# A change to a kernel

A Trainium2 kernel in raw Bass. Each change is traced through the code before it is run; then its result is given, and at the end why.

## The inputs

The reference program's inputs, by name, type and shape:

~~~text
x: float32 [8, 64, 512]
ctx_1024: float32 [8, 1601, 512]
mask_SxS2_ik0: int32 [64, 1601]
L0_xattn_Wq: float32 [512, 512]
L0_xattn_Wk: float32 [512, 512]
L0_xattn_Wv: float32 [512, 512]
L0_xattn_gru_wih: float32 [1536, 512]
L0_xattn_gru_whh: float32 [1536, 512]
L0_xattn_gru_bih: float32 [1536]
L0_xattn_gru_bhh: float32 [1536]
L0_xattn_slot_norm_w: float32 [512]
L0_xattn_input_norm_w: float32 [512]
L0_attn_ln_w: float32 [512]
L0_attn_ln_b: float32 [512]
L0_attn_A_log: float32 [512, 16]
L0_attn_B_mat: float32 [512, 16]
L0_attn_C_mat: float32 [512, 16]
L0_attn_D_vec: float32 [512]
L0_attn_out_w: float32 [512, 512]
L0_attn_out_b: float32 [512]
L0_attn_ln2_w: float32 [512]
L0_attn_ln2_b: float32 [512]
L0_attn_ffn1_w: float32 [2048, 512]
L0_attn_ffn1_b: float32 [2048]
L0_attn_ffn2_w: float32 [512, 2048]
L0_attn_ffn2_b: float32 [512]
L0_ffn_conv_w: float32 [512, 512, 3]
L0_ffn_conv_b: float32 [512]
L0_ffn_wqkv: float32 [1536, 512]
L0_ffn_bqkv: float32 [1536]
L0_ffn_wo: float32 [512, 512]
L0_ffn_bo: float32 [512]
L0_ffn_ln1_g: float32 [512]
L0_ffn_ln1_b: float32 [512]
L0_ffn_gate_w: float32 [512, 8]
L0_ffn_gate_b: float32 [8]
L0_ffn_w1: float32 [8, 512, 2048]
L0_ffn_b1: float32 [8, 2048]
L0_ffn_w2: float32 [8, 2048, 512]
L0_ffn_b2: float32 [8, 512]
L0_ffn_ln2_g: float32 [512]
L0_ffn_ln2_b: float32 [512]
L1_xattn_Wq: float32 [512, 512]
L1_xattn_bq: float32 [512]
L1_xattn_Wk: float32 [512, 512]
L1_xattn_bk: float32 [512]
L1_xattn_Wv: float32 [512, 512]
L1_xattn_bv: float32 [512]
L1_xattn_Wo: float32 [512, 512]
L1_xattn_bo: float32 [512]
L1_attn_Wq: float32 [512, 512]
L1_attn_bq: float32 [512]
L1_attn_Wk: float32 [512, 512]
L1_attn_bk: float32 [512]
L1_attn_Wv: float32 [512, 512]
L1_attn_bv: float32 [512]
L1_attn_Wo: float32 [512, 512]
L1_attn_bo: float32 [512]
L1_ffn_router_w: float32 [512, 8]
L1_ffn_w1: float32 [8, 512, 2048]
L1_ffn_w2: float32 [8, 2048, 512]
~~~

## The kernel

This version passes the check below. Parts that the changes do not touch are left out, as marked.

~~~python
import numpy as np
import concourse.bass as bass
from concourse import mybir
from contextlib import ExitStack, contextmanager
FP32, BF16, I32 = mybir.dt.float32, mybir.dt.bfloat16, mybir.dt.int32
FP32R = mybir.dt.float32r
ALU, ACT, AX = mybir.AluOpType, mybir.ActivationFunctionType, mybir.AxisListType
B, S, D = 8, 64, 512
T = B * S
P = 128
KC = D // P
M = 1601
MT = -(-M // P)
# ... lines 14 to 18 left out
E_, F = 8, 2048
# ... lines 20 to 22 left out
RING = 4
# ... lines 24 to 36 left out
VAT, _n = {}, 0
for _k, _w in VECS:
    VAT[_k] = _n
    _n += _w
NVEC = _n
# ... lines 42 to 47 left out
SQ = ["ident", "ones_d", "ones", "blockmask", "causal", "earlier", "rot"]
class Marks:
    def __init__(self):
        self.at, self.per = {}, {}
class Steps:
# ... lines 53 to 55 left out
    def load(self, key, name=None, by=16):
        self.count[key] = self.count.get(key, 0) + by
        if name:
            self.new.at[name] = (key, self.count[key], self.inside)
        return self.sems[key], by
    def step(self, name=None, by=1):
        return self.load(self.own_key, name, by)
    def same(self, name, other=None):
        self.new.at[name] = self.new.at[other] if other else (self.own_key, self.count[self.own_key], self.inside)
    def done(self, name, back=0):
        key, n, loop = self.marks.at.get(name, (self.own_key, 1, None))
        per, reps = self.marks.per.get((loop, key), (0, 1))
        if loop is None:
            return self.sems[key], n
        if loop == self.inside:
            assert n - per * back >= 0, (name, n, per)
            return self.sems[key], n - per * back + self.i * per
        return self.sems[key], n + per * (reps - 1)
    def last(self, *names, back=0):
        last = {}
        for name in names:
            key, n, _ = self.marks.at.get(name, (self.own_key, 1, None))
            if n >= last.get(key, (0, None))[0]:
                last[key] = n, name
        return [self.done(name, back) for _, name in last.values()]
    def ahead(self, name, key, loop):
        self.new.at[name] = (key, self.count[key], loop)
    def own(self):
        n = self.count.get(self.own_key, 0)
        if self.inside is not None:
            n = n + self.i * self.marks.per.get((self.inside, self.own_key), (0, 1))[0]
        return self.sems[self.own_key], n
    @contextmanager
    def loop(self, eng, name, reps):
        before = dict(self.count)
        with eng.Fori(0, reps) as i:
            self.i, self.inside = i, name
            yield i
        self.i, self.inside = None, None
        for key, n in list(self.count.items()):
            per = n - before.get(key, 0)
            if per:
# ... lines 98 to 104 stand in the diff
def build(nc, marks, new, t, stages=(1, 2, 3, 4, 5, 6)):
    ctx = ExitStack()
    with ctx:
        address = {}
# ... lines 109 to 113 left out
        X = sb("X", [P, KC, T])
        TS = [sb(f"T{k}", [P, KC, T]) for k in range(6)]
        ring = [sb(f"ring{s}", [P, KC, D]) for s in range(RING)]
        RA, RB, RC = (sb(n, [P, MT * D]) for n in ("RA", "RB", "RC"))
# ... lines 118 to 126 left out
        C = {n: sq[:, k, :] for k, n in enumerate(SQ)}
        vec = sb("vec", [P, NVEC])
        rows = sb("rows", [P, NROW])
        gw = sb("gw", [P, 2, KC, E_])
# ... lines 131 to 134 left out
        rstd = sb("rstd", [P, T])
# ... lines 136 to 142 left out
        ring_part = [part(f"W_part{s}", f"ring{s}") for s in range(RING)]
        WH = [part("W_high0", "RB", 2), part("W_high1", "RC", 2), part("W_high2", "RA", 2)]
        XH, XL = part("X_high", "T4"), part("X_low", "T5")
# ... lines 146 to 149 left out
        assert address["T5"] == address["T4"] + 4 * KC * T and address["T1"] == address["T0"] + 4 * KC * T
        GH = [part("G_high0", "RA", 0), part("G_high1", "RA", 1)]
        SLH, SLL = part("state_high", "RA", 2), part("state_low", "T1")
        SNH, SNL = part("update_high", "T5"), part("update_low", "PTs")
# ... lines 154 to 159 stand in the diff
        def v(name, c=0):
            k = VAT[name] + c
            return vec[:, k:k + 1]
        def row(name, n):
# ... lines 164 to 166 left out
        def bank(k, n=512):
            return PS[:, k, 0:n]
        EXPERT = ["a0", "a1", "b0", "a2", "b1", "a3", "b2", "b3"]
# ... lines 170 to 183 left out
        if 6 in stages:
            order += [("s6.moe", None)]
        slot, before, place = {}, {}, 0
        last = [None] * RING
# ... lines 188 to 197 stand in the diff
                last[place % RING] = name
                place += 1
        before_wk_high = before.get("s4.wo")
        if 4 in stages:
# ... lines 202 to 204 left out
        def wt(name):
            return ring[slot[name]]
# ... lines 207 to 216 left out
        bank_reader = {}
        def linear_pe(pe, at, tag, terms, banks, outs, after=(), chunks=None):
# ... lines 219 to 236 left out
        def linear_out(act, at, tag, banks, outs, op):
            for n, oc in enumerate(outs):
                act.wait_ge(*at.done(f"{tag}.{oc}"))
                op(bank(banks[n % len(banks)]), oc).then_inc(*at.step(f"{tag}.{oc}.out"))
# ... lines 241 to 247 stand in the diff
            for c in range(KC):
                pe.wait_ge(*at.done(f"{tag}.square.{c}"))
                mm = pe.matmul(bank(6), C["ones_d"], squared[:, c, :], start=(c == 0), stop=(c == KC - 1))
            mm.then_inc(*at.step(f"{tag}.var"))
            bank_reader[6] = f"{tag}.root"
        def token_sums(pe, at, done, x, ready, cols):
            for c in range(KC):
                if c < len(ready):
                    pe.wait_ge(*at.done(ready[c]))
# ... lines 257 to 264 left out
        def spread_pe(pe, at, done, ready, x, k0):
            pe.wait_ge(*at.done(ready))
            for u in range(NTG):
                r = slice(u * HD, (u + 1) * HD)
                mm = pe.matmul(PS[:, k0 + u, 3 * P:4 * P], C["ident"][r, u * HD:u * HD + 1].broadcast_to([HD, P]), x[r, :], start=True, stop=True)
            mm.then_inc(*at.step(done))
        def norm_mean(pe, at, tag, x, after, k0=0):
            if bank_reader.get(6):
                pe.wait_ge(*at.done(bank_reader[6]))
            token_sums(pe, at, f"{tag}.mean", x, after, slice(0, P))
            for k in range(k0, k0 + NTG):
                if k != 6 and bank_reader.get(k):
                    pe.wait_ge(*at.done(bank_reader[k]))
            spread_pe(pe, at, f"{tag}.mean.all", f"{tag}.mean.out", MEAN, k0)
        def norm_squares(pe, at, tag, squared):
# ... lines 280 to 287 stand in the diff
            norm_squares(pe, at, tag, TS[5])
            norm_scale(pe, at, tag)
        def norm_root(act, at, tag, eps):
            act.wait_ge(*at.done(f"{tag}.var"))
            act.activation(RSTD, PS[:, 6, P:2 * P], ACT.Sqrt, bias=v(eps)).then_inc(*at.step(f"{tag}.root"))
        def norm_act(act, at, tag, eps, xc):
            act.activation(unread[:, :], C["ident"][:, 0:1], ACT.Sqrt).then_inc(*at.step())
            for c in range(KC):
# ... lines 296 to 309 stand in the diff
                    op = dve.scalar_tensor_tensor(out=by_group(y[:, c, :]), in0=by_group(xc[:, c, :]), scalar=v(w, c), in1=spread(k0),
                                                    op0=ALU.mult, op1=ALU.mult)
                else:
                    op = dve.tensor_tensor(by_group(y[:, c, :]), by_group(xc[:, c, :]), spread(k0), ALU.mult)
                op.then_inc(*at.step(f"{tag}.done.{c}"))
                if b:
# ... lines 316 to 321 stand in the diff
            pe.matmul(ps, a, xl, start=False, stop=False)
            return pe.matmul(ps, b, xh, start=False, stop=stop)
        SL, SN, UP, RG, ZG = TS[0], TS[1], TS[2], TS[3], TS[4]
# ... lines 325 to 334 left out
        GRU = [("whh0", "r", 0, True, False), ("whh2", "gh", 4, True, True), ("wih0", "r", 0, False, True),
# ... lines 336 to 407 left out
        def s1_pe(pe, at):
# ... lines 409 to 444 left out
            for it in range(3):
# ... lines 446 to 514 left out
                def recurrent(k):
                    w, tag, banks, first, last = GRU[k]
                    xh, xl, ready = (SLH, SLL, "state") if w[:3] == "whh" else (SNH, SNL, "update")
# ... lines 518 to 561 left out
        def s1_act(act, at):
# ... lines 563 to 565 left out
            def merged_out(j, kcs):
                g = GATES[j]
                for kc in kcs:
# ... lines 569 to 571 left out
                    act.activation(SPARE[j][kc], bank(MBANK[j][kc]).rearrange("p (c k) -> p c k", c=KC), ACT.Copy,
                                   scale=v("in_w", kc)).then_inc(*at.step(f"s1.m{g}.{kc}.out"))
# ... lines 574 to 585 left out
            def root(b):
# ... lines 587 to 598 left out
            for it in range(3):
# ... lines 600 to 632 left out
                def high(k):
                    w = f"{L}.{GRU[k][0]}"
                    act.wait_ge(*at.done(w))
                    if k >= 2:
                        act.wait_ge(*at.done(f"{L}.{GRU[k - 2][0]}.used"))
                    act.activation(GH[k % 2][:, :, :], wt(w)[:, :, :], ACT.Copy).then_inc(*at.step(w + ".high"))
# ... lines 639 to 714 left out
        def s1_dve(dve, at):
# ... lines 716 to 741 left out
            for it in range(3):
# ... lines 743 to 792 left out
                def low(k):
# ... lines 794 to 839 left out
                for c in range(KC):
                    dve.wait_ge(*at.own())
                    dve.wait_ge(*at.done(f"{L}.gx.{c}"))
                    dve.tensor_tensor(UP[:, c, :], UP[:, c, :], bank(c), ALU.add).then_inc(*at.step(f"{L}.pre.{c}"))
                    at.same(f"{L}.gx.{c}.out", f"{L}.pre.{c}")
                low(5)
                for c in range(KC):
                    dve.wait_ge(*at.done(f"{L}.n.{c}"))
                    dve.tensor_tensor(RG[:, c, :], SL[:, c, :], UP[:, c, :], ALU.subtract).then_inc(*at.step())
                for c in range(KC):
                    dve.wait_ge(*at.done(f"{L}.z.{c}.out"))
                    dve.wait_ge(*at.own())
                    dve.tensor_tensor(RG[:, c, :], RG[:, c, :], ZG[:, c, :], ALU.mult).then_inc(*at.step())
                dve.wait_ge(*at.done(f"{L}.z.3"))
                dve.wait_ge(*at.own())
                for c in range(KC):
                    dve.tensor_tensor(SL[:, c, :], UP[:, c, :], RG[:, c, :], ALU.add).then_inc(*at.step(f"{L}.sl.{c}"))
                at.same(f"{L}.sl")
            dve.wait_ge(*at.own())
            for c in range(KC):
                dve.tensor_tensor(X[:, c, :], X[:, c, :], SL[:, c, :], ALU.add).then_inc(*at.step(f"x1.{c}"))
# ... lines 861 to 874 stand in the diff
                at.same(w(k) + ".used", f"{tag}.h{s}.3")
# ... lines 876 to 883 stand in the diff
                        mm = triple(pe, bank(4 + oc), high_at(k), w(k), c, oc, HH[s % 2][:, c, :], HL[s % 2][:, c, :],
# ... lines 885 to 890 stand in the diff
                    at.same(f"{tag}.Y{s}", f"{tag}.y3")
# ... lines 892 to 952 stand in the diff
        def FFN(k):
            return f"s2.ffn{1 if EXPERT[k][0] == 'a' else 2}_{EXPERT[k][1]}"
        def s2_pool(pool, at):
            pool.wait_ge(*at.done("s2.decay"))
            pool.tensor_tensor(pw[:, 0], abc[:, 1], abc[:, 2], ALU.mult).then_inc(*at.step())
# ... lines 958 to 967 stand in the diff
                    pe.wait_ge(*at.done(bank_reader[c]))
                y = bank(c).rearrange("p (b s) -> p b s", b=B)
                for j in range(S):
# ... lines 971 to 974 left out
                        mm.then_inc(*at.step(f"s2.lags.{c}.{j // LAGS}"))
                bank_reader[c] = "s2.silu"
            linear_pe(pe, at, "s2.out", [("s2.out", Y2)], (0, 1, 2, 3), range(KC), ["s2.silu"])
# ... lines 978 to 991 stand in the diff
                n = pe_from[c] * S
                act.activation(Y2[:, c, n:T], bank(c)[:, n:T], ACT.Silu).then_inc(*at.step())
# ... lines 994 to 1009 stand in the diff
                for c, b0, b1 in dve_shares:
# ... lines 1011 to 1027 stand in the diff
                dve.scalar_tensor_tensor(out=X[:, c, :], in0=bank(4 + c), scalar=v("ffn2_b", c), in1=X[:, c, :],
                                             op0=ALU.add, op1=ALU.add).then_inc(*at.step(f"s2.ffn.y{c}.out"))
            at.same("x2", "s2.ffn.y3.out")
        KBD = [RB4[0], RB4[1]]
        PT = RC4[1]
        probs = [x.rearrange("p c (h k) -> p (c h) k", k=P) for x in (RC4[0], RA4[0])]
# ... lines 1034 to 1038 left out
        def attn_pool(pool, at, tag, K, ready):
# ... lines 1040 to 1042 left out
            for due in at.last(*ready):
                pool.wait_ge(*due)
# ... lines 1045 to 1146 left out
        def values_pe(pe, at, tag, w, x, banks):
            for tt in range(T // P):
# ... lines 1149 to 1155 left out
                mm.then_inc(*at.step(f"{tag}.{tt}"))
                bank_reader[k] = f"{tag}.{tt}.out"
            at.same(w + ".used", f"{tag}.3")
        def values_dve(dve, at, tag, V, bias, banks):
            for tt in range(T // P):
                dve.wait_ge(*at.done(f"{tag}.{tt}"))
# ... lines 1162 to 1191 stand in the diff
                dve.tensor_tensor(ga, ps, row("gate_b", E_).unsqueeze(1).broadcast_to([P, 4, E_]), ALU.add).then_inc(*at.step(f"{tag}.logits.out"))
            else:
                dve.tensor_copy(ga, ps).then_inc(*at.step(f"{tag}.logits.out"))
            dve.wait_ge(*at.own())
            dve.tensor_reduce(gst[:, 0:4], ga, AX.X, ALU.max).then_inc(*at.step())
            dve.wait_ge(*at.own())
            dve.tensor_tensor(ga, ga, bc(gst[:, 0:4]), ALU.subtract).then_inc(*at.step(f"{tag}.sub"))
            dve.wait_ge(*at.done(f"{tag}.exp"))
            dve.tensor_reduce(gst[:, 4:8], ga, AX.X, ALU.add).then_inc(*at.step())
            dve.wait_ge(*at.own())
            dve.reciprocal(gst[:, 4:8], gst[:, 4:8]).then_inc(*at.step())
            dve.wait_ge(*at.own())
            dve.tensor_tensor(ga, ga, bc(gst[:, 4:8]), ALU.mult).then_inc(*at.step(f"{tag}.probs"))
        def s3_pool(pool, at):
            if 2 in stages:
                pool.wait_ge(*at.done("x2"))
# ... lines 1208 to 1215 stand in the diff
                pe.wait_ge(*due)
            for oc in range(KC):
                if bank_reader.get(oc):
# ... lines 1219 to 1230 left out
            linear_pe(pe, at, "s3.q", [("s3.wq", X3)], (4, 5, 6, 7), range(KC), cv)
            linear_pe(pe, at, "s3.k", [("s3.wk", X3)], (0, 1, 2, 3), range(KC))
            values_pe(pe, at, "s3.v", "s3.wv", X3, (4, 5, 6, 7))
# ... lines 1234 to 1257 stand in the diff
            linear_out(act, at, "s3.cv", (0, 1, 2, 3), range(KC), lambda ps, c: act.activation(X3[:, c, :], ps, ACT.Identity, bias=v("conv_b", c)))
# ... lines 1259 to 1274 stand in the diff
            dve.wait_ge(*at.own())
            dve.tensor_copy(XPAD[:, :, :, 1:S + 1].rearrange("p c b s -> p (c b) s"),
# ... lines 1277 to 1304 stand in the diff
            dve.wait_ge(*at.own())
            norm_dve(dve, at, "s3.ln2", X3, acc, w="ln2_g", b="ln2b3", xc=X3)
            dve.wait_ge(*at.own())
            for c in range(KC):
                dve.tensor_tensor(X[:, c, :], X[:, c, :], acc[:, c, :], ALU.add).then_inc(*at.step(f"x3.{c}"))
# ... lines 1310 to 1326 left out
        SCALE = HD ** -0.5
# ... lines 1328 to 1479 left out
        def s4_act(act, at):
# ... lines 1481 to 1506 left out
            def turn_out(b, s):
                to, of = turn_wait(act, at, b, s)
# ... lines 1509 to 1520 left out
        def s4_dve(dve, at):
# ... lines 1522 to 1534 left out
            def maxima(b, g, h, q):
# ... lines 1536 to 1540 left out
                dve.tensor_tensor_reduce(out=prob[2 * a + q][:, cols].rearrange("p (j m) -> p j m", m=MB),
                                         in0=PS[:, 2 * q:2 * q + 2, 0:MB], in1=maskneg[:, cols].rearrange("p (j m) -> p j m", m=MB),
                                         scale=-SCALE, scalar=least4[a][q][:, 0:1] if h else 3e38, op0=ALU.add, op1=ALU.min,
# ... lines 1544 to 1559 left out
            def turn_out(b, s):
                to, of = turn_wait(dve, at, b, s)
# ... lines 1562 to 1802 left out
        def _(sync):
            at = Steps(sems, "out_stored", marks, new)
            for dst, src in ((X[:, :, :], t["x"]), (sq[:, :, :], t["squares"]), (vec[:, :], t["vecs"])):
                sync.dma_start(dst, src).then_inc(*at.load("x_loaded", "x"))
            for name, tile in order:
                if tile == "made":
                    for dst, src in ((rows[:, :], t["rows"]), (gw[:, :, :, :], t["gates"]), (misc[:, 256:448].rearrange("p (a b) -> p a b", a=3), t["abc"])):
                        sync.dma_start(dst, src).then_inc(*at.load("consts_loaded", "consts"))
                    at.same("abc", "consts")
                    continue
                if tile is not None:
                    if before[name]:
                        sync.wait_ge(*at.done(before[name] + ".used"))
                    if before[name] == "s1.0.G":
                        sync.wait_ge(*at.done("s1.G.stored"))
                    source = t["tiles"][tile] if isinstance(tile, int) else scratch[("s1.G", "s1.m0", "s1.m1", "s1.m2").index(tile)]
                    if not isinstance(tile, int):
                        sync.wait_ge(*at.done(f"{tile}.stored"))
# ... lines 1821 to 1834 stand in the diff
                        sync.dma_start(wt6(n), t["experts6"][0, n]).then_inc(*at.load(home6[n][1]))
                        at.ahead(f"s6.w{n}", home6[n][1], "s6.loop")
                    with at.loop(sync, "s6.loop", E_ // 2 - 1) as i:
                        for n in range(AHEAD6, 2 * AHEAD6):
                            sync.wait_ge(*at.done(f"s6.w{n - AHEAD6}.used"))
                            sync.dma_start(wt6(n), t["experts6"][i, n]).then_inc(*at.load(home6[n % AHEAD6][1], f"s6.w{n}"))
                        for n in range(AHEAD6):
                            sync.wait_ge(*at.done(f"s6.w{n + AHEAD6}.used"))
                            sync.dma_start(wt6(n), t["experts6"][i + 1, n]).then_inc(*at.load(home6[n][1]))
                    for n in range(AHEAD6, 2 * AHEAD6):
                        sync.wait_ge(*at.done(f"s6.w{n - AHEAD6}.used"))
                        sync.dma_start(wt6(n), t["experts6"][E_ // 2 - 1, n]).then_inc(*at.load(home6[n % AHEAD6][1]))
            sync.wait_ge(*at.done(f"x{max(stages)}"))
            sync.dma_start(t["out"], X[:, :, :]).then_inc(*at.load("out_stored", "stored"))
            sync.wait_ge(sems["out_stored"], 16)
        @block.gpsimd
        def _(pool):
            at = Steps(sems, "pool_done", marks, new)
# ... lines 1853 to 1878 left out
            at = Steps(sems, "vector_done", marks, new)
            dve.wait_ge(*at.done("x"))
            dve.tensor_copy(idb[:, :], C["ident"]).then_inc(*at.step("idb", AHEAD))
# ... lines 1882 to 1887 left out
def layout(i):
# ... lines 1889 to 1904 left out
    src = dict(slot_w=g + "slot_norm_w", in_w=g + "input_norm_w", bih=g + "gru_bih", bhh=g + "gru_bhh", ln_w=a0 + "ln_w",
               ln_b=a0 + "ln_b", D=a0 + "D_vec", out_b=a0 + "out_b", ln2_w=a0 + "ln2_w", ln2_b=a0 + "ln2_b",
               ffn1_b=a0 + "ffn1_b", ffn2_b=a0 + "ffn2_b", conv_b=f0 + "conv_b", bqkv=f0 + "bqkv", bo3=f0 + "bo",
               ln1_g=f0 + "ln1_g", ln1_b=f0 + "ln1_b", ln2_g=f0 + "ln2_g", ln2b3=f0 + "ln2_b", b1=f0 + "b1", b2=f0 + "b2",
# ... lines 1909 to 1915 left out
    gates = np.stack([f(f0 + "gate_w").reshape(KC, P, E_), f("L1_ffn_router_w").reshape(KC, P, E_)]).transpose(2, 0, 1, 3)
# ... lines 1917 to 1953 left out
~~~

## The check

Each version is built for the chip and then run in the instruction-level simulator with its race detector on. The run must end, and the outputs must be finite and agree with the reference within bounds. A version can fail by a data race, a semaphore race, a deadlock, NaN or inf, wrong values, a read of memory that it has not written, or a refusal by the build. The simulator fills memory that was never written with NaN and refuses most reads of bytes that still belong to an earlier tile.

## Change 1, to the kernel above

~~~diff
--- before.py
+++ after.py
@@ -98,7 +98,7 @@
                 self.new.per[name, key] = (per, reps)
                 self.count[key] = n + per * (reps - 1)
 def sem_names():
-    return (["tensor_done", "scalar_done", "vector_done", "pool_done", "x_loaded", "consts_loaded", "G_stored", "merged_stored0", "merged_stored1", "merged_stored2", "mask_loaded", "out_stored"]
+    return (["tensor_done", "scalar_done", "vector_done", "pool_done", "x_loaded", "consts_loaded", "G_stored", "merged_stored0", "merged_stored1", "merged_stored2", "mask_loaded", "out_stored", "gates_stored", "gates_spread"]
             + [f"weights_loaded{s}" for s in range(RING)]
             + [f"spare_loaded{s}" for s in range(4)]
             + [f"ctxT_loaded{u}{h}" for u in (0, 1) for h in (0, 1)] + [f"ctxN_loaded{u}{h}" for u in (0, 1) for h in (0, 1)])
@@ -154,6 +154,7 @@
         SQ1 = nc.alloc_sbuf_tensor_at("squares1", [P, KC, T], FP32, offset=address["PTs"])
         unused3 = nc.alloc_sbuf_tensor_at("unused", [P, 3, D], BF16, offset=address["maskneg"])
         unused = [unused3[:, k, :] for k in range(3)]
+        gates_out = nc.dram_tensor("gates_of_tokens", (E_, T), FP32).ap()
         scratch = [nc.dram_tensor(f"merged{k}", (P, KC, D), FP32).ap() for k in range(4)]
         QB = PR[:, 1, 0:KC * P].rearrange("p (c k) -> p c k", c=KC)
         PS = ctx.enter_context(nc.psum_tensor("PS", [P, 8, 512], FP32))
@@ -188,10 +189,11 @@
         for name, tile in order:
             if tile is None:
                 place = -(-place // RING) * RING
-                before[name] = [x for x in last if x]
-                for k, x in enumerate(EXPERT if name == "s3.moe" else ()):
-                    slot[f"{name}.{x}"] = k % RING
-                    last[k % RING] = f"{name}.{x}"
+                for k in range(len(EXPERT) * E_ if name == "s3.moe" else 0):
+                    tag = f"{name}{k // 8}.{EXPERT[k % 8]}"
+                    slot[tag] = k % RING
+                    before[tag] = last[k % RING]
+                    last[k % RING] = tag
             else:
                 slot[name] = place % RING
                 before[name] = last[place % RING]
@@ -241,7 +243,7 @@
         def chunk_steps(name, suffix=""):
             return [f"{name}{c}{suffix}" for c in range(KC)]
         NTG = T // P
-        MEAN, RSTD = rstd[:, 0:P], rstd[:, P:2 * P]
+        MEAN, RSTD, RSTD2 = (rstd[:, k * P:(k + 1) * P] for k in range(3))
         def norm_var(pe, at, tag, squared):
             if bank_reader.get(6):
                 pe.wait_ge(*at.done(bank_reader[6]))
@@ -280,8 +282,7 @@
             token_sums(pe, at, f"{tag}.var", squared, [f"{tag}.square.{c}" for c in range(KC)], slice(P, 2 * P))
             bank_reader[6] = f"{tag}.root"
         def norm_scale(pe, at, tag, k0=0):
-            pe.wait_ge(*at.done(f"{tag}.centred.{KC - 1}"))
-            spread_pe(pe, at, f"{tag}.scale", f"{tag}.inverse", RSTD, k0)
+            spread_pe(pe, at, f"{tag}.scale", f"{tag}.inverse", RSTD2 if tag == "s2.ln1" else RSTD, k0)
             bank_reader.update({k0 + u: f"{tag}.done" for u in range(NTG)})
         def norm_pe(pe, at, tag, x, after):
             norm_mean(pe, at, tag, x, after)
@@ -296,14 +297,16 @@
                 act.wait_ge(*at.done(f"{tag}.centred.{c}"))
                 act.activation(TS[5][:, c, :], xc[:, c, :], ACT.Square).then_inc(*at.step(f"{tag}.square.{c}"))
             norm_root(act, at, tag, eps)
-        def norm_dve(dve, at, tag, x, y, w=None, b=None, xc=None, k0=0):
+        def norm_centre(dve, at, tag, x, xc, k0=0):
             dve.wait_ge(*at.done(f"{tag}.mean"))
             dve.tensor_copy(MEAN, PS[:, 6, 0:P]).then_inc(*at.step(f"{tag}.mean.out"))
             dve.wait_ge(*at.done(f"{tag}.mean.all"))
             for c in range(KC):
                 dve.tensor_tensor(by_group(xc[:, c, :]), by_group(x[:, c, :]), spread(k0), ALU.subtract).then_inc(*at.step(f"{tag}.centred.{c}"))
+        def norm_inverse(dve, at, tag):
             dve.wait_ge(*at.done(f"{tag}.root"))
             dve.reciprocal(RSTD, RSTD).then_inc(*at.step(f"{tag}.inverse"))
+        def norm_apply(dve, at, tag, xc, y, w=None, b=None, k0=0):
             dve.wait_ge(*at.done(f"{tag}.scale"))
             for c in range(KC):
                 if w:
@@ -316,6 +319,10 @@
                     dve.wait_ge(*at.own())
                     dve.tensor_scalar(y[:, c, :], y[:, c, :], v(b, c), None, ALU.add).then_inc(*at.step(f"{tag}.done.{c}"))
             at.same(f"{tag}.done")
+        def norm_dve(dve, at, tag, x, y, w=None, b=None, xc=None, k0=0):
+            norm_centre(dve, at, tag, x, xc, k0)
+            norm_inverse(dve, at, tag)
+            norm_apply(dve, at, tag, xc, y, w, b, k0)
         def triple(pe, ps, high, w, c, oc, xh, xl, start, stop):
             a, b = high[:, c, oc * P:(oc + 1) * P], ring_part[slot[w]][:, c, oc * P:(oc + 1) * P]
             pe.matmul(ps, a, xh, start=start, stop=False)
@@ -861,14 +868,14 @@
             at.same("x1")
         def high_at(k):
             return WH[2] if k == 0 else WH[k % 2]
-        def expert_pe(pe, at, tag, w, inloop):
+        def expert_pe(pe, at, tag, w, ahead=None, between=None):
             def hidden(s, k):
                 pe.wait_ge(*at.done(w(k) + ".low"))
                 for oc in range(KC):
                     if s:
                         pe.wait_ge(*at.done(f"{tag}.h{s - 1}.{oc}.out"))
-                    elif inloop:
-                        pe.wait_ge(*at.done(f"{tag}.h3.{oc}.out", back=1))
+                    elif ahead:
+                        pe.wait_ge(*at.done(f"{ahead}.h3.{oc}.out"))
                     for c in range(KC):
                         mm = triple(pe, bank(oc), high_at(k), w(k), c, oc, XH[:, c, :], XL[:, c, :], c == 0, c == KC - 1)
                     mm.then_inc(*at.step(f"{tag}.h{s}.{oc}"))
@@ -876,8 +883,8 @@
             def output(s, k):
                 pe.wait_ge(*at.done(w(k) + ".low"))
                 for oc in range(KC):
-                    if s == 0 and inloop:
-                        pe.wait_ge(*at.done(f"{tag}.y{oc}.out", back=1))
+                    if s == 0 and bank_reader.get(4 + oc):
+                        pe.wait_ge(*at.done(bank_reader[4 + oc]))
                     for c in range(KC):
                         if oc == 0:
                             pe.wait_ge(*at.done(f"{tag}.h{s}.{c}.low"))
@@ -885,6 +892,7 @@
                                     s == 0 and c == 0, s == FS - 1 and c == KC - 1)
                     if s == FS - 1:
                         mm.then_inc(*at.step(f"{tag}.y{oc}"))
+                        bank_reader[4 + oc] = f"{tag}.y{oc}.out"
                 if s < FS - 1:
                     mm.then_inc(*at.step(f"{tag}.Y{s}"))
                 else:
@@ -892,61 +900,60 @@
                 at.same(w(k) + ".used", f"{tag}.Y{s}")
             for k, x in enumerate(EXPERT):
                 (hidden if x[0] == "a" else output)(int(x[1]), k)
-        def first_high_act(act, at, w):
-            act.wait_ge(*at.done(w(0)))
-            act.activation(high_at(0)[:, :, :], wt(w(0))[:, :, :], ACT.Copy).then_inc(*at.step(w(0) + ".high"))
-        def expert_act(act, at, tag, w, func, bias, raw, inloop):
-            def high(k):
-                act.wait_ge(*at.done(w(k)))
-                if k >= 3:
-                    act.wait_ge(*at.done(w(k - 2) + ".used"))
-                elif inloop:
-                    act.wait_ge(*at.done(w((0, 7, 6)[k]) + ".used", back=1))
-                act.activation(high_at(k)[:, :, :], wt(w(k))[:, :, :], ACT.Copy).then_inc(*at.step(w(k) + ".high"))
-            if inloop:
-                high(0)
+                if between and k in between:
+                    between[k]()
+            bank_reader.update({k: f"{tag}.h3.{k}.out" for k in range(4)})
+        def expert_high(act, at, w, k, ahead=None):
+            act.wait_ge(*at.done(w(k)))
+            if k >= 3:
+                act.wait_ge(*at.done(w(k - 2) + ".used"))
+            elif ahead:
+                act.wait_ge(*at.done(ahead((0, 7, 6)[k]) + ".used"))
+            act.activation(high_at(k)[:, :, :], wt(w(k))[:, :, :], ACT.Copy).then_inc(*at.step(w(k) + ".high"))
+        def expert_low(eng, at, w, k):
+            eng.wait_ge(*at.done(w(k) + ".high"))
+            eng.tensor_tensor(ring_part[slot[w(k)]][:, :, :], wt(w(k))[:, :, :], high_at(k)[:, :, :].bitcast(FP32),
+                              ALU.subtract).then_inc(*at.step(w(k) + ".low"))
+        def expert_act(act, at, tag, w, func, bias, raw, made, ahead=None, w_ahead=None):
             for k, x in enumerate(EXPERT):
-                if k + 1 < len(EXPERT):
-                    high(k + 1)
+                for n in range(k, k + 2):
+                    if n == made and n < len(EXPERT):
+                        expert_high(act, at, w, n, w_ahead)
+                        made += 1
                 if x[0] != "a":
                     continue
                 s = int(x[1])
                 if s >= 2:
                     act.wait_ge(*at.done(f"{tag}.Y{s - 2}"))
-                elif inloop:
-                    act.wait_ge(*at.done(f"{tag}.Y{s + 2}", back=1))
+                elif ahead:
+                    act.wait_ge(*at.done(f"{ahead}.Y{s + 2}"))
                 for oc in range(KC):
                     act.wait_ge(*at.done(f"{tag}.h{s}.{oc}"))
                     if s:
                         act.wait_ge(*at.done(f"{tag}.h{s - 1}.{oc}.low"))
-                    elif inloop:
-                        act.wait_ge(*at.done(f"{tag}.h3.{oc}.low", back=1))
+                    elif ahead:
+                        act.wait_ge(*at.done(f"{ahead}.h3.{oc}.low"))
                     act.activation(raw[:, oc, :], bank(oc), func, bias=bias(4 * s + oc)).then_inc(*at.step())
                     act.activation(HH[s % 2][:, oc, :], bank(oc), func, bias=bias(4 * s + oc)).then_inc(*at.step(f"{tag}.h{s}.{oc}.out"))
-        def first_low_pool(pool, at, w):
-            pool.wait_ge(*at.done(w(0) + ".high"))
-            pool.tensor_tensor(ring_part[slot[w(0)]][:, :, :], wt(w(0))[:, :, :], high_at(0)[:, :, :].bitcast(FP32),
-                               ALU.subtract).then_inc(*at.step(w(0) + ".low"))
-        def expert_dve(dve, at, tag, w, raw):
+        def expert_dve(dve, at, tag, w, raw, made):
             for k, x in enumerate(EXPERT):
-                if k + 1 < len(EXPERT):
-                    dve.wait_ge(*at.done(w(k + 1) + ".high"))
-                    dve.tensor_tensor(ring_part[slot[w(k + 1)]][:, :, :], wt(w(k + 1))[:, :, :], high_at(k + 1)[:, :, :].bitcast(FP32),
-                                      ALU.subtract).then_inc(*at.step(w(k + 1) + ".low"))
+                if k + 1 < len(EXPERT) and k + 1 >= made:
+                    expert_low(dve, at, w, k + 1)
                 if x[0] == "a":
                     s = int(x[1])
                     for oc in range(KC):
                         dve.wait_ge(*at.done(f"{tag}.h{s}.{oc}.out"))
                         dve.tensor_tensor(HL[s % 2][:, oc, :], raw[:, oc, :], HH[s % 2][:, oc, :].bitcast(FP32),
                                           ALU.subtract).then_inc(*at.step(f"{tag}.h{s}.{oc}.low"))
-        def split_act(act, at, tag, x, ready):
+        def split_act(act, at, tag, x, ready, b):
             for c in range(KC):
                 act.wait_ge(*at.done(f"{ready}.{c}"))
-                act.activation(XH[:, c, :], x[:, c, :], ACT.Copy).then_inc(*at.step(f"{tag}.high{c}"))
-        def split_dve(dve, at, tag, x):
+                act.activation(XH[:, c, :], x[:, c, :], ACT.Identity, bias=v(b, c)).then_inc(*at.step(f"{tag}.high{c}"))
+        def split_dve(dve, at, tag, x, b):
             for c in range(KC):
                 dve.wait_ge(*at.done(f"{tag}.high{c}"))
-                dve.tensor_tensor(XL[:, c, :], x[:, c, :], XH[:, c, :].bitcast(FP32), ALU.subtract).then_inc(*at.step(f"{tag}.split"))
+                dve.scalar_tensor_tensor(out=XL[:, c, :], in0=x[:, c, :], scalar=v(b, c), in1=XH[:, c, :].bitcast(FP32),
+                                         op0=ALU.add, op1=ALU.subtract).then_inc(*at.step(f"{tag}.split"))
         abc = misc[:, 256:448].rearrange("p (a c n) -> p a c n", a=3, c=KC)
         R2, N2, Y2 = TS[0], TS[1], TS[2]
         xn, y = (a[:, :, :].rearrange("p c (b s) -> p c b s", b=B) for a in (N2, Y2))
@@ -958,10 +965,16 @@
             for j in range(1, S):
                 pool.wait_ge(*at.own())
                 pool.tensor_tensor(pw[:, j], pw[:, j - 1], abc[:, 0], ALU.mult).then_inc(*at.step("s2.powers"))
-            first_low_pool(pool, at, FFN)
+            expert_low(pool, at, FFN, 0)
         def s2_pe(pe, at):
-            norm_pe(pe, at, "s2.ln", X, chunk_steps("x1.") if 1 in stages else ["x"])
-            norm_pe(pe, at, "s2.ln1", R2, chunk_steps("s2.ln.done."))
+            norm_mean(pe, at, "s2.ln", X, chunk_steps("x1.") if 1 in stages else ["x"])
+            norm_squares(pe, at, "s2.ln", TS[5])
+            for k in range(4, 8):
+                if k != 6 and bank_reader.get(k):
+                    pe.wait_ge(*at.done(bank_reader[k]))
+            norm_scale(pe, at, "s2.ln1")
+            spread_pe(pe, at, "s2.ln.scale", "s2.ln.inverse", RSTD, 4)
+            bank_reader.update({k: "s2.ln.done" for k in range(4, 8)})
             pe.wait_ge(*at.done("s2.ln1.done"))
             for c in CONV_PE:
                 if bank_reader.get(c):
@@ -978,14 +991,13 @@
             norm_pe(pe, at, "s2.ln2", R2, chunk_steps("s2.out.", ".out"))
             for due in at.last("s2.split", *(f"s2.out.{c}.out" for c in range(KC))):
                 pe.wait_ge(*due)
-            expert_pe(pe, at, "s2.ffn", FFN, False)
-            bank_reader.update({k: f"s2.ffn.h3.{k}.out" for k in range(4)})
-            bank_reader.update({4 + k: f"s2.ffn.y{k}.out" for k in range(4)})
+            expert_pe(pe, at, "s2.ffn", FFN)
         def s2_act(act, at):
             if 1 not in stages:
                 diagonals_act(act, at, range(DIAGS))
-            norm_act(act, at, "s2.ln", "eps5", N2)
-            norm_act(act, at, "s2.ln1", "eps5", N2)
+            norm_act(act, at, "s2.ln", "eps5", R2)
+            act.wait_ge(*at.done("s2.ln1.var"))
+            act.activation(RSTD2, RSTD2, ACT.Sqrt, bias=v("eps5")).then_inc(*at.step("s2.ln1.root"))
             diagonals_act(act, at, range(DIAGS, len(lag_groups)))
             for c in CONV_PE:
                 act.wait_ge(*at.done(f"s2.lags.{c}.{S // LAGS - 1}"))
@@ -994,16 +1006,24 @@
             act.wait_ge(*at.done("s2.conv"))
             for c, b0, b1 in dve_shares:
                 act.activation(Y2[:, c, b0 * S:b1 * S], Y2[:, c, b0 * S:b1 * S], ACT.Silu).then_inc(*at.step("s2.silu"))
-            first_high_act(act, at, FFN)
+            expert_high(act, at, FFN, 0)
             norm_act(act, at, "s2.ln2", "eps5", N2)
-            split_act(act, at, "s2", N2, "s2.ln2.done")
-            expert_act(act, at, "s2.ffn", FFN, ACT.Gelu, lambda k: v("ffn1_b", k), TS[3], False)
+            split_act(act, at, "s2", N2, "s2.ln2.done", "ln2_b")
+            expert_act(act, at, "s2.ffn", FFN, ACT.Gelu, lambda k: v("ffn1_b", k), TS[3], 1)
         def s2_dve(dve, at):
             if 1 not in stages:
                 response_dve(dve, at)
-            norm_dve(dve, at, "s2.ln", X, R2, xc=N2)
-            dve.wait_ge(*at.own())
-            norm_dve(dve, at, "s2.ln1", R2, N2, w="ln_w", b="ln_b", xc=N2)
+            norm_centre(dve, at, "s2.ln", X, R2)
+            norm_inverse(dve, at, "s2.ln")
+            dve.wait_ge(*at.own())
+            dve.tensor_tensor(RSTD2, RSTD, RSTD, ALU.mult).then_inc(*at.step())
+            dve.wait_ge(*at.own())
+            dve.tensor_tensor(RSTD2, RSTD2, PS[:, 6, P:2 * P], ALU.mult).then_inc(*at.step("s2.ln1.var"))
+            dve.wait_ge(*at.done("s2.ln1.root"))
+            dve.reciprocal(RSTD2, RSTD2).then_inc(*at.step())
+            dve.wait_ge(*at.own())
+            dve.tensor_tensor(RSTD2, RSTD2, RSTD, ALU.mult).then_inc(*at.step("s2.ln1.inverse"))
+            norm_apply(dve, at, "s2.ln1", R2, N2, "ln_w", "ln_b")
             for c, b0, b1 in dve_shares:
                 dve.tensor_scalar(Y2[:, c, b0 * S:b1 * S], N2[:, c, b0 * S:b1 * S], kconv[:, c, 0:1], None, ALU.mult).then_inc(*at.step("s2.conv"))
             for j in range(1, S):
@@ -1011,17 +1031,19 @@
                     dve.wait_ge(sems["vector_done"], at.count["vector_done"] - len(dve_shares) + 1)
                     dve.scalar_tensor_tensor(out=y[:, c, b0:b1, j:S], in0=xn[:, c, b0:b1, 0:S - j], scalar=kconv[:, c, j:j + 1],
                                                  in1=y[:, c, b0:b1, j:S], op0=ALU.mult, op1=ALU.add).then_inc(*at.step("s2.conv"))
+            norm_apply(dve, at, "s2.ln", R2, R2, k0=4)
             for c in range(KC):
                 dve.wait_ge(*at.done(f"s2.out.{c}"))
+                dve.wait_ge(*at.own())
                 dve.scalar_tensor_tensor(out=R2[:, c, :], in0=bank(c), scalar=v("out_b", c), in1=R2[:, c, :],
                                              op0=ALU.add, op1=ALU.add).then_inc(*at.step(f"s2.out.{c}.out"))
             at.same("s2.res", "s2.out.3.out")
             dve.wait_ge(*at.own())
-            norm_dve(dve, at, "s2.ln2", R2, N2, w="ln2_w", b="ln2_b", xc=N2)
-            split_dve(dve, at, "s2", N2)
+            norm_dve(dve, at, "s2.ln2", R2, N2, w="ln2_w", xc=N2)
+            split_dve(dve, at, "s2", N2, "ln2_b")
             for c in range(KC):
                 dve.tensor_tensor(X[:, c, :], X[:, c, :], R2[:, c, :], ALU.add).then_inc(*at.step())
-            expert_dve(dve, at, "s2.ffn", FFN, TS[3])
+            expert_dve(dve, at, "s2.ffn", FFN, TS[3], 1)
             for c in range(KC):
                 dve.wait_ge(*at.done(f"s2.ffn.y{c}"))
                 dve.wait_ge(*at.own())
@@ -1162,30 +1184,30 @@
                 dve.tensor_tensor(V[:, tt, :], bank(banks[tt % len(banks)]), row(bias, D), ALU.add).then_inc(*at.step(f"{tag}.{tt}.out"))
         XPAD = RC[:, 4200:4200 + KC * B * (S + 2)].rearrange("p (c b s) -> p c b s", c=KC, b=B)
         X3, Q3, K3, V3, O3 = TS[1], TS[2], TS[3], TS[4], TS[0]
-        def MOE(k):
-            return f"s3.moe.{EXPERT[k]}"
+        def MOE(i):
+            return lambda k: f"s3.moe{i}.{EXPERT[k]}"
         PB = RA[:, 0:E_ * T].rearrange("p (e t) -> p e t", e=E_)
         gl = misc[:, 64:96].rearrange("p (a e) -> p a e", e=E_)
         gm, gs = misc[:, 96:100], misc[:, 100:104]
         gT = misc[0:E_, 0:0 + 512]
-        ga = RC[:, 0:32].rearrange("p (a e) -> p a e", e=E_)
-        gst = RC[:, 64:128]
-        def gate_pe(pe, at, tag, x, w, after):
+        ga = rstd[:, 3 * P:3 * P + 32].rearrange("p (a e) -> p a e", e=E_)
+        gst = rstd[:, 3 * P + 32:3 * P + 96]
+        def gate_pe(pe, at, tag, x, w, after, k=0):
             for due in at.last(*after):
                 pe.wait_ge(*due)
-            if bank_reader.get(0):
-                pe.wait_ge(*at.done(bank_reader[0]))
+            if bank_reader.get(k):
+                pe.wait_ge(*at.done(bank_reader[k]))
             for tt in range(T // P):
                 for c in range(KC):
-                    mm = pe.matmul(PS[:, 0, tt * E_:(tt + 1) * E_], x[:, c, tt * P:(tt + 1) * P], gw[:, w, c, :],
+                    mm = pe.matmul(PS[:, k, tt * E_:(tt + 1) * E_], x[:, c, tt * P:(tt + 1) * P], gw[:, w, c, :],
                                       start=(c == 0), stop=(c == KC - 1))
             mm.then_inc(*at.step(f"{tag}.logits"))
-            bank_reader[0] = f"{tag}.logits.out"
+            bank_reader[k] = f"{tag}.logits.out"
         def gate_act(act, at, tag):
             act.wait_ge(*at.done(f"{tag}.sub"))
             act.activation(ga, ga, ACT.Exp).then_inc(*at.step(f"{tag}.exp"))
-        def gate_dve(dve, at, tag, bias):
-            ps = PS[:, 0, 0:32].rearrange("p (a e) -> p a e", e=E_)
+        def gate_dve(dve, at, tag, bias, k=0):
+            ps = PS[:, k, 0:32].rearrange("p (a e) -> p a e", e=E_)
             bc = lambda a: a.unsqueeze(2).broadcast_to([P, 4, E_])
             dve.wait_ge(*at.done(f"{tag}.logits"))
             if bias:
@@ -1208,8 +1230,13 @@
             pool.memset(XPAD[:, :, :, 0:1], 0.0).then_inc(*at.step())
             pool.memset(XPAD[:, :, :, S + 1:S + 2], 0.0).then_inc(*at.step("s3.pad"))
             attn_pool(pool, at, "s3.at", K3, [f"s3.k.{c}.out" for c in range(KC)])
-            with at.loop(pool, "s3.loop", E_) as i:
-                first_low_pool(pool, at, MOE)
+            expert_low(pool, at, MOE(0), 0)
+            pool.wait_ge(*at.done("s3.gT.out"))
+            pool.dma_start(gates_out, gT).then_inc(*at.load("gates_stored", "s3.gates"))
+            pool.wait_ge(*at.done("s3.gates"))
+            pool.dma_start(PB, gates_out.unsqueeze(0).broadcast_to([P, E_, T])).then_inc(*at.load("gates_spread", "s3.pb"))
+            for i in range(1, E_):
+                expert_low(pool, at, MOE(i), 0)
         def s3_pe(pe, at):
             norm_pe(pe, at, "s3.ln", X, chunk_steps("s2.ffn.y", ".out") if 2 in stages else ["x"])
             for due in at.last("s3.padded", "s3.pad"):
@@ -1234,24 +1261,16 @@
             attn_pe(pe, at, "s3.at", Q3, V3, [f"s3.q.{c}.out" for c in range(KC)] + [f"s3.v.{c}.out" for c in range(4)])
             linear_pe(pe, at, "s3.o", [("s3.wo", O3)], (0, 1, 2, 3), range(KC), ["s3.at.O3.out"])
             norm_pe(pe, at, "s3.ln1", X3, [f"s3.o.{c}.out" for c in range(KC)])
-            gate_pe(pe, at, "s3.g", X3, 0, ["s3.ln1.done"])
-            pe.wait_ge(*at.done("s3.g.probs"))
-            for tt in range(4):
-                mm = pe.transpose(PS[0:E_, 1, tt * P:(tt + 1) * P], ga[:, tt, :], C["ident"])
-            mm.then_inc(*at.step("s3.gT"))
-            pe.wait_ge(*at.done("s3.gT.out"))
-            for x in range(E_):
-                k = 2 + x % 2
-                if x >= 2:
-                    pe.wait_ge(*at.done(f"s3.pb.{x - 2}.out"))
-                mm = pe.matmul(bank(k), C["ident"][0:E_, x:x + 1].broadcast_to([E_, P]), gT, start=True, stop=True)
-                mm.then_inc(*at.step(f"s3.pb.{x}"))
-            for due in at.last("s3.pb.6.out", "s3.pb.7.out", "s3.split"):
-                pe.wait_ge(*due)
-            with at.loop(pe, "s3.loop", E_) as i:
-                expert_pe(pe, at, "s3.moe", MOE, True)
-            bank_reader.update({k: f"s3.moe.h3.{k}.out" for k in range(4)})
-            bank_reader.update({4 + k: f"s3.moe.y{k}.out" for k in range(4)})
+            def gates_turned():
+                pe.wait_ge(*at.done("s3.g.probs"))
+                for tt in range(4):
+                    mm = pe.transpose(PS[0:E_, 5, tt * P:(tt + 1) * P], ga[:, tt, :], C["ident"])
+                mm.then_inc(*at.step("s3.gT"))
+                bank_reader[5] = "s3.gT.out"
+            pe.wait_ge(*at.done("s3.split"))
+            for i in range(E_):
+                expert_pe(pe, at, f"s3.moe{i}", MOE(i), f"s3.moe{i - 1}" if i else None,
+                          {0: lambda: gate_pe(pe, at, "s3.g", X3, 0, ["s3.x4.3"], 4), 1: gates_turned} if i == 0 else None)
             norm_pe(pe, at, "s3.ln2", X3, chunk_steps("s3.x5."))
         def s3_act(act, at):
             norm_act(act, at, "s3.ln", "eps5", TS[0])
@@ -1259,16 +1278,16 @@
             linear_out(act, at, "s3.q", (4, 5, 6, 7), range(KC), lambda ps, c: act.activation(Q3[:, c, :], ps, ACT.Identity, bias=v("bqkv", c)))
             linear_out(act, at, "s3.k", (0, 1, 2, 3), range(KC), lambda ps, c: act.activation(K3[:, c, :], ps, ACT.Identity, bias=v("bqkv", 4 + c)))
             attn_act(act, at, "s3.at")
+            expert_high(act, at, MOE(0), 0)
+            expert_high(act, at, MOE(0), 1)
             norm_act(act, at, "s3.ln1", "eps5", X3)
-            split_act(act, at, "s3", X3, "s3.ln1.done")
+            split_act(act, at, "s3", X3, "s3.ln1.done", "ln1_b")
             gate_act(act, at, "s3.g")
             act.wait_ge(*at.done("s3.gT"))
-            act.activation(gT, PS[0:E_, 1, :], ACT.Copy).then_inc(*at.step("s3.gT.out"))
-            for x in range(E_):
-                act.wait_ge(*at.done(f"s3.pb.{x}"))
-                act.activation(PB[:, x, :], bank(2 + x % 2), ACT.Copy).then_inc(*at.step(f"s3.pb.{x}.out"))
-            with at.loop(act, "s3.loop", E_) as i:
-                expert_act(act, at, "s3.moe", MOE, ACT.Relu, lambda k: vec[:, bass.ds(i * 16 + (VAT["b1"] + k), 1)], TS[0], True)
+            act.activation(gT, PS[0:E_, 5, :], ACT.Copy).then_inc(*at.step("s3.gT.out"))
+            for i in range(E_):
+                expert_act(act, at, f"s3.moe{i}", MOE(i), ACT.Relu, lambda k: v("b1", 16 * i + k), TS[0], 0 if i else 2,
+                           f"s3.moe{i - 1}" if i else None, MOE(i - 1) if i else None)
             norm_act(act, at, "s3.ln2", "eps5", X3)
         def s3_dve(dve, at):
             norm_dve(dve, at, "s3.ln", X, TS[0], xc=TS[0])
@@ -1277,28 +1296,34 @@
                                 TS[0][:, :, :].rearrange("p c (b s) -> p (c b) s", s=S)).then_inc(*at.step("s3.padded"))
             values_dve(dve, at, "s3.v", V3, "bv3", (4, 5, 6, 7))
             attn_dve(dve, at, "s3.at", K3, [f"s3.k.{c}.out" for c in range(KC)], O3, C["blockmask"])
+            expert_low(dve, at, MOE(0), 1)
             for c in range(KC):
                 dve.wait_ge(*at.done(f"s3.o.{c}"))
                 dve.scalar_tensor_tensor(out=X3[:, c, :], in0=bank(c), scalar=v("bo3", c), in1=X3[:, c, :],
                                              op0=ALU.add, op1=ALU.add).then_inc(*at.step(f"s3.o.{c}.out"))
             dve.wait_ge(*at.own())
-            norm_dve(dve, at, "s3.ln1", X3, X3, w="ln1_g", b="ln1_b", xc=X3)
-            gate_dve(dve, at, "s3.g", True)
-            split_dve(dve, at, "s3", X3)
+            norm_dve(dve, at, "s3.ln1", X3, X3, w="ln1_g", xc=X3)
+            split_dve(dve, at, "s3", X3, "ln1_b")
+            dve.wait_ge(*at.own())
+            for c in range(KC):
+                dve.tensor_scalar(X3[:, c, :], X3[:, c, :], v("ln1_b", c), None, ALU.add).then_inc(*at.step(f"s3.x4.{c}"))
+            gate_dve(dve, at, "s3.g", True, 4)
             acc, tmp = TS[2], TS[3]
-            dve.memset(acc[:, :, :], 0.0).then_inc(*at.step("s3.acc0"))
-            dve.wait_ge(*at.done("s3.pb.7.out"))
-            with at.loop(dve, "s3.loop", E_) as i:
-                expert_dve(dve, at, "s3.moe", MOE, TS[0])
+            for i in range(E_):
+                L = f"s3.moe{i}"
+                expert_dve(dve, at, L, MOE(i), TS[0], 0 if i else 2)
+                if i == 0:
+                    dve.wait_ge(*at.done("s3.pb"))
                 for c in range(KC):
-                    dve.wait_ge(*at.done(f"s3.moe.y{c}"))
+                    dve.wait_ge(*at.done(f"{L}.y{c}"))
+                    to = tmp if i else acc
                     dve.wait_ge(*at.own())
-                    dve.scalar_tensor_tensor(out=tmp[:, c, :], in0=bank(4 + c), scalar=vec[:, bass.ds(i * 4 + (VAT["b2"] + c), 1)],
-                                                 in1=PB[:, i, :], op0=ALU.add, op1=ALU.mult).then_inc(*at.step(f"s3.moe.y{c}.out"))
-                    dve.wait_ge(*at.own())
-                    dve.tensor_tensor(acc[:, c, :], acc[:, c, :], tmp[:, c, :], ALU.add).then_inc(*at.step())
-            dve.wait_ge(*at.own())
-            dve.wait_ge(*at.done("s3.moe.y3"))
+                    dve.scalar_tensor_tensor(out=to[:, c, :], in0=bank(4 + c), scalar=v("b2", 4 * i + c), in1=PB[:, i, :],
+                                             op0=ALU.add, op1=ALU.mult).then_inc(*at.step(f"{L}.y{c}.out"))
+                    if i:
+                        dve.wait_ge(*at.own())
+                        dve.tensor_tensor(acc[:, c, :], acc[:, c, :], tmp[:, c, :], ALU.add).then_inc(*at.step())
+            dve.wait_ge(*at.own())
             for c in range(KC):
                 dve.tensor_tensor(X3[:, c, :], X3[:, c, :], acc[:, c, :], ALU.add).then_inc(*at.step(f"s3.x5.{c}"))
             at.same("s3.x5")
@@ -1821,14 +1846,12 @@
                     sync.dma_start(ring[slot[name]][:, :, :], source).then_inc(*at.load(f"weights_loaded{slot[name]}", name))
                     continue
                 if name == "s3.moe":
-                    for x in before[name]:
-                        sync.wait_ge(*at.done(x + ".used"))
-                if name == "s3.moe":
-                    with at.loop(sync, "s3.loop", E_) as i:
+                    for i in range(E_):
                         for k, x in enumerate(EXPERT):
-                            prev = EXPERT[(k - RING) % 8]
-                            sync.wait_ge(*at.done(f"{name}.{prev}.used", back=0 if k >= RING else 1))
-                            sync.dma_start(ring[k % RING][:, :, :], t["experts3"][i, k]).then_inc(*at.load(f"weights_loaded{k % RING}", f"{name}.{x}"))
+                            tag = f"{name}{i}.{x}"
+                            if before[tag]:
+                                sync.wait_ge(*at.done(before[tag] + ".used"))
+                            sync.dma_start(ring[k % RING][:, :, :], t["experts3"][i, k]).then_inc(*at.load(f"weights_loaded{k % RING}", tag))
                 else:
                     for n in range(AHEAD6):
                         sync.wait_ge(*at.done(home6[n][2]))
~~~

### Trace

1. Hunks, in order.
   - `sem_names`: adds `gates_stored` and `gates_spread`.
   - DRAM: `gates_out`, shape (8, 512).
   - Placement: 64 tags `s3.moe{i}.{x}`, each with `slot` and `before`.
   - `rstd` [128, 512]: `RSTD2` takes columns 256:384.
   - `norm_scale`: loses its wait on `centred.3`. `norm_dve` is cut into centre, inverse and apply.
   - Expert helpers: `inloop` becomes `ahead`. `expert_pe` gains `between`. `expert_high` and `expert_low` replace the first-weight helpers, with a `made` count.
   - Splits: the bias moves into `split_act` and `split_dve`.
   - s2: the variance of `ln1` is derived on the Vector engine. `s2.ln.scale` is spread into banks 4 to 7 and `norm_apply` for `s2.ln` comes after the convolution.
   - Gates: `ga` and `gst` move to `rstd` columns 384:480. The gate bank becomes 4 and the transpose bank 5.
   - s3: the loop is unrolled by 8, `PB` is filled by two DMAs, and the gates are computed inside expert 0.
   - sync: 64 unrolled loads.

2. Ring. For k = 0 to 3, `before[tag] = last[k % RING]` names earlier weights. For k = 4, tag `s3.moe0.b1` sits in slot 0 with before `s3.moe0.a0`. For k = 8, `s3.moe1.a0` sits in slot 0 with before `s3.moe0.b1`. For k = 63, `s3.moe7.b3` sits in slot 3 with before `s3.moe7.a2`. Each `.used` name is set by `at.same(w(k) + ".used", ...)` with the same prefix, since `MOE(i)` builds `s3.moe{i}.`. The loads close. Whether left-out stage 4 lines use an old `s3.moe.` name cannot be seen.

3. Does the dropped wait on `centred.3` let `scale` overwrite the means that centring still reads? `spread_pe` waits for `{tag}.inverse`, a later count of the same `vector_done`. Every centring instruction adds one to that semaphore before the count can be reached, so the wait covers them.

4. s2 norm. `RSTD2` = RSTD·RSTD, then times `PS[:, 6, P:2 * P]`, the variance. ACT takes the root with eps, and the Vector engine inverts it and multiplies by RSTD. That is r·1/sqrt(v·r²+eps), the two norms in a row. A `dve.wait_ge(*at.own())` stands between each dependent pair except around the root, where ACT waits for `s2.ln1.var` and the Vector engine for `s2.ln1.root`. The Vector engine has only one PSUM tensor input here, as the Trainium skill's PSUM page requires.

5. May PE write bank 6 (columns 384:512) for `s2.ln.scale` while bank 6 is being read? PE has already waited for `s2.ln1.inverse`, which follows both the Vector engine's variance read and ACT's root. Banks 4, 5 and 7 have their readers waited on in the new loop. Afterwards `bank_reader` 4 to 7 is `s2.ln.done`, and the s2.ln2 `norm_mean` waits for it on bank 6. PE uses banks 0 to 3 for `s2.out` meanwhile, so no bank is shared.

6. R2 is now written at centring. It is TS[0], also `SL`. `s2.ln.mean` needs all four `x1.{c}`, whose instructions are the last printed readers of SL. The in-place scaling of R2 is followed by `dve.wait_ge(*at.own())` before each residual add.

7. Splits: high is `Identity` of x plus bias; low is `(x + b) - high`. The operands are legal (a [P,1] scalar, SBUF tensors). `done.{c}` precedes each.

8. Gate storage: `ga` is 384:416 and `gst` is 416:480 of 512, clear of MEAN, RSTD and RSTD2. `gates_out` is written only after `s3.gT.out`, and read back only after `pool.wait_ge(*at.done("s3.gates"))`, which asks for 16. `PB` covers RA 0:4096. The Vector engine waits for `s3.pb` before the first `PB[:, i, :]`.

9. Early highs: `expert_high` 0 and 1 run right after `attn_act`. Whether attention still reads those thirds of RA and RC depends on lines left out.

10. Order of the engines at expert 0, with `EXPERT = ["a0", "a1", "b0", "a2", ...]`.
    - PE: `pe.wait_ge(*at.done("s3.split"))`, then k = 0: `hidden(0, 0)`, with neither `s` nor `ahead`, so no wait on an ACT output. Then `between[0]` runs `gate_pe`, which waits for `s3.x4.3` and bank 4's reader, and gives `s3.g.logits`.
    - Vector: split, `s3.x4.{c}`, then `gate_dve`: waits for logits, gives `s3.g.sub`, waits for `s3.g.exp`, gives `s3.g.probs`. Only then `expert_dve`.
    - ACT: `split_act`, `gate_act` (waits for sub, gives exp), then `act.wait_ge(*at.done("s3.gT"))`, then the copy `s3.gT.out`, and only then `expert_act` for i = 0.
    Up to `s3.g.probs` nothing is blocked: logits need only a0's matmuls before them on PE.

11. PE at k = 1: x is "a1", so `hidden(1, 1)` runs before `between[1]`, because the `between` call stands after `(hidden if x[0] == "a" else output)(int(x[1]), k)`. In `hidden`, `if s:` holds and PE executes `pe.wait_ge(*at.done(f"{tag}.h{s - 1}.{oc}.out"))`, that is `s3.moe0.h0.0.out`. Who gives it? Only `expert_act`: `act.activation(HH[s % 2]...).then_inc(*at.step(f"{tag}.h{s}.{oc}.out"))`, on ACT's own `scalar_done`.

12. Can ACT reach it? ACT stands at the wait for `s3.gT`, incremented by the last transpose of `gates_turned`, which is `between[1]` and follows `hidden(1, 1)` on PE. So PE waits for h0.0.out, ACT for `s3.gT`, and each increment lies behind the other's wait.

13. Could a count pass by other means? `s3.gT` is a `tensor_done` value after the four `h1.{oc}` steps, which PE has not issued. `h0.0.out` is a `scalar_done` value two steps past `s3.gT.out`, since ACT's raw-copy step precedes it; ACT has not issued even the `s3.gT.out` copy. PE is the only source of the first, ACT of the second. Both stay short for ever.

14. Others pile up behind: Pool waits for `s3.gT.out`, the Vector engine for `s3.moe0.h0.0.out`. Neither feeds the cycle, so neither can break it. Placed at k = 1, the transpose needs ACT to have drained a0 first, and ACT drains a0 only after the transpose.

15. Ranking. The cycle in steps 11 to 13 is met on every schedule, as it needs only program order on two engines. The open places (early highs in step 9, unseen names in step 2) are possible at most. The s2 rework shows no fault in the printed lines. The forecast is that the version hangs in stage 3 at expert 0, with PE and ACT waiting on each other.

Verdict before the run: it deadlocks (chance of passing: 3 in 100).

### Result

The version deadlocked.

~~~text
DeadlockException: Deadlock detected!
simulate(): machine quiescent with 62 timeline(s) still parked — deadlock:
  core 0 I-187: parked on SemWait { wait: SyncWait { sync_type: semaphore, id: 100, ant_name: Some("tensor_done"), wait_mode: sem_ge_imm, wait_value: Some(402), wait_reg: None }, receive_overhead_ns: 0 }
  core 0 I-19078: parked on SemWait { wait: SyncWait { sync_type: semaphore, id: 101, ant_name: Some("scalar_done"), wait_mode: sem_ge_imm, wait_value: Some(650), wait_reg: None }, receive_overhead_ns: 7 }
  core 0 I-1912: parked on SemWait { wait: SyncWait { sync_type: semaphore, id: 100, ant_name: Some("tensor_done"), wait_mode: sem_ge_imm, wait_value: Some(403), wait_reg: None }, receive_overhead_ns: 8 }
[cut]
~~~

## Trying a fix

Steps 11 to 13 found it. By their order tensor_done 402 is h1.3, the sync queue's wait to reuse a1's slot; 403 is s3.gT, ACT's wait; scalar_done 650 is h0.0.out, wanted by PE and Vector. The list is cut. The transposes must precede a1.

~~~diff
--- before.py
+++ after.py
@@ -1271,5 +1271,5 @@
             for i in range(E_):
                 expert_pe(pe, at, f"s3.moe{i}", MOE(i), f"s3.moe{i - 1}" if i else None,
-                          {0: lambda: gate_pe(pe, at, "s3.g", X3, 0, ["s3.x4.3"], 4), 1: gates_turned} if i == 0 else None)
+                          {0: lambda: (gate_pe(pe, at, "s3.g", X3, 0, ["s3.x4.3"], 4), gates_turned())} if i == 0 else None)
             norm_pe(pe, at, "s3.ln2", X3, chunk_steps("s3.x5."))
         def s3_act(act, at):
~~~

After a0 and the logits, PE waits for s3.g.probs, which needs only gate_act and gate_dve, both ahead of their engines' expert code. The transposes then release ACT before a1 asks for h0.0.out. Counts follow program order, and bank 5 keeps its reader before b0. The remaining risk is a fault further on that the deadlock hid: the gate DMAs, the unrolled experts or names in left-out stage 4 lines. Chance of passing: 86 in 100.

The patched version passed the check.

The run confirms that the moved transposes remove the deadlock and that no hidden fault fails this check; the patched version was not run on a chip. It is a cure: PE's program order now matches ACT's. a1's matmuls no longer stand on PE between the logits and the transposes. "The transposes must precede a1" is too strong: ACT's `s3.gT` wait and copy could instead follow its a0 outputs.

## Why change 1 failed

The rule comes from the code: each engine's stream is in order, so a wait holds back every increment behind it, and two engines both stop when each waits for an increment that stands behind the other's wait. The earlier kernel ran the gate and the transposes before its expert loop on every engine that had a part in them, so no expert step lay between.

A chip would hang too (not run); the Trainium skill's page on debugging hangs lists unsatisfiable semaphore waits as a cause.

The trace in hindsight. The forecast was right, and by the real cause. Steps 11 to 13 decided it, and they hold. Step 9 (early highs) and the name doubt in step 2 rested on left-out lines. The patched version keeps both and passed, which settles them for the simulator only.

To carry over. When an increment moves later in one engine's stream, as by a callback between another block's steps, list every engine that waits for it and where that wait stands. Check that no wait the increment has moved past needs, directly or through other engines, an increment that stands behind one of those waits.
